# A change to a kernel

A Trainium2 kernel in raw Bass. Each change is traced through the code before it is run; then its result is given, and at the end why.

## The inputs

From the reference program:

~~~python
kernel_name = 'mk_recurrent_d1_jaxref_r4_1ce301'
~~~

The reference program's inputs, by name, type and shape:

~~~text
L0_attn_x: float32 [2, 2048, 256]
L0_attn_W_qkv: float32 [768, 256]
L0_attn_W_proj: float32 [256, 256]
L0_attn_b_proj: float32 [256]
L0_attn_ln_gamma: float32 [256]
L0_attn_ln_beta: float32 [256]
L0_attn_spatial_centers: float32 [256, 2]
L0_ffn_wqkv: float32 [2, 256, 1536]
L0_ffn_q_scale: float32 [2, 64]
L0_ffn_k_scale: float32 [2, 64]
L0_ffn_wo: float32 [2, 512, 256]
L0_ffn_ln_g: float32 [2, 256]
L0_ffn_ln_b: float32 [2, 256]
L0_ffn_w1: float32 [2, 256, 1364]
L0_ffn_b1: float32 [2, 1364]
L0_ffn_w2: float32 [2, 682, 256]
L0_ffn_b2: float32 [2, 256]
~~~

## The kernel

This version passes the check below. Parts that the changes do not touch are left out, as marked.

~~~python
from contextlib import ExitStack
import numpy as np
import concourse.bass as bass
from concourse import mybir
P = 128
F32 = mybir.dt.float32
BF16 = mybir.dt.bfloat16
ALU = mybir.AluOpType
ACT = mybir.ActivationFunctionType
AX = mybir.AxisListType
RMAX = bass.bass_isa.ReduceOp.max
BANK = 512
B, N, D = 2, 2048, 256
T = B * N
HEADS, HD = 16, 16
SCALE = float(HD) ** -0.5
PTS = 256
LN_EPS = 1e-5
CHUNK = 512
NCHUNK = T // CHUNK
JT = CHUNK // P
NMB = 2 * D // P
QC = N // CHUNK
KB = N // P
STEPS = B * QC * KB
GROUPS = B * QC
PARTS = 3
TERM_ROWS = 6 * HD
SHIFT_ROWS = 2
# ... lines 30 to 39 stand in the diff
VW = 32
LAYERS = 2
WINDOW = 128
NWIN = N // WINDOW
LH, LD = 8, 64
COLS = 64
INNER = LH * LD
PAIR = P // LD
NPAIR = LH // PAIR
HID = int(D * 4 * 2 / 3)
HB = 6
FULL = HID // P
REST = HID - FULL * P
SHARED = 2 * FULL
SHARED_ROWS = 64 + REST
PLAIN_SPOT = ((2, 0), (2, 1), (3, 0), (3, 1), (3, 2))
U_WAITS = {0: 2, 2: 3, 3: 4, 4: 6}
# ... lines 57 to 62 left out
BIAS_STRENGTH = 0.1
PV_PLAN = {10: (0, 0, 0), 12: (0, 0, 1), 14: (0, 4, 0), 0: (-1, 4, 1),
           2: (-1, 8, 0), 4: (-1, 8, 1), 6: (-1, 12, 0), 7: (-1, 12, 1)}
HALF = CHUNK // 2
SUMS_STEP = 7
FIRST_STEP = 9
def build(nc, x, wqkT, wvT, wpT, b_proj, gamma, beta, centers, centersT, wqkv, qk_gain, qk_gain_swapped, rotary,
          wo, ln_gain, ln_bias, w1, b1, w2, b2, out):
    xT_dram = nc.dram_tensor("xT_scratch", (2, P, T), F32, kind="Internal").ap()
    q_dram = nc.dram_tensor("q_parts", (HEADS, HD, PARTS, T), BF16, kind="Internal").ap()
    k_dram = nc.dram_tensor("k_parts", (HEADS, HD, PARTS, T), BF16, kind="Internal").ap()
    res_dram = nc.dram_tensor("res_scratch", (T, D), F32, kind="Internal").ap()
    acc_dram = nc.dram_tensor("acc_scratch", (B, HEADS, P, N), F32, kind="Internal").ap()
    with ExitStack() as top:
        def sem(name):
            return top.enter_context(nc.semaphore(name))
        banks = top.enter_context(nc.psum_tensor("banks", [P, 8, BANK], F32))
# ... lines 80 to 86 stand in the diff
        wp_sb = keep("wp_sb", [P, 2, D], F32)
        b1_sb = keep("b1_sb", [P, LAYERS, SHARED + 1], F32)
        b2_sb = keep("b2_sb", [P, LAYERS, 2], F32)
        lng_sb = keep("lng_sb", [P, LAYERS, 2], F32)
        lnb_sb = keep("lnb_sb", [P, LAYERS, 2], F32)
        gains = keep("gains", [P, LAYERS, 4, LD], F32)
        early = ExitStack()
        def sb(name, shape, dt):
            return early.enter_context(nc.sbuf_tensor(name, shape, dt))
        wqk_sb = sb("wqk_sb", [P, 2, 2 * D], F32)
        wv_sb = sb("wv_sb", [P, 2, D], F32)
        gamma_sb = sb("gamma_sb", [P, D], F32)
        beta_sb = sb("beta_sb", [P, D], F32)
        bproj_sb = sb("bproj_sb", [P, D], F32)
        crow = sb("crow", [P, 2, PTS], F32)
        ccol = sb("ccol", [P, 3, 2], F32)
        dist = sb("dist", [P, 3, PTS], F32)
        dtmp = sb("dtmp", [P, 3, PTS], F32)
        bias_exp = sb("bias_exp", [P, 3, PTS], F32)
        dmax = sb("dmax", [P, 8], F32)
        v_all = sb("v_all", [P, T // P, D], F32)
        q_aug = sb("q_aug", [P, B, N], BF16)
        k_aug = sb("k_aug", [P, B, N], BF16)
# ... lines 110 to 116 stand in the diff
        x_in = pb("x_in", [P, 2, JT, D], F32)
        xn = pb("xn", [P, 2, JT, D], F32)
        xn2 = pb("xn2", [P, JT, D], F32)
        xnT = pb("xnT", [P, 2, 2, CHUNK], F32)
        stats = pb("stats", [P, JT, 6], F32)
        total = pb("total", [P, JT, 2], F32)
        between = pb("between", [P, JT], F32)
        mean = pb("mean", [P, 2, JT], F32)
        variances = pb("variances", [P, 2, 2, JT], F32)
        roots = pb("roots", [P, 2, 2, JT], F32)
        rstd = pb("rstd", [P, 2, 2, JT], F32)
        ratio = pb("ratio", [P, 2, JT], F32)
        rest = pb("rest", [P, NMB, CHUNK], F32)
        parts = pb("parts", [P, NMB, PARTS, CHUNK], BF16)
        phase1.close()
        probs = sb("probs", [P, PRING, CHUNK], F32)
        acc_sb = sb("acc_sb", [P, CHUNK], F32)
# ... lines 134 to 159 left out
        uT = flat_pT[:, :, HB * WINDOW:2 * HB * WINDOW].rearrange("p b (j t) -> p b j t", t=WINDOW)
        oT = fb("oT", [P, B, NPAIR, WINDOW])
        fstats = fb("fstats", [P, B, 6])
        fmv = fb("fmv", [P, B, 2])
        hn = fb("hn", [P, B, D])
        hnT = fb("hnT", [P, B, 2, WINDOW])
        yT = fb("yT", [P, B, 2, WINDOW])
        heads_win = fb("heads_win", [P, B, 2, 2, 4, WINDOW])
        heads_T = fb("heads_T", [P, B, 2, WINDOW])
        x_win = fb("x_win", [P, B, D])
        res_win = fb("res_win", [P, B, D])
        silu = fb("silu", [P, B, D])
        s_win = fb("s_win", [P, B, D])
        y_tok = fb("y_tok", [P, B, D])
        wo_sb = fb("wo_sb", [P, LAYERS, NPAIR, D])
        late.close()
        consts_in = sem("consts_in")
# ... lines 177 to 183 stand in the diff
        dist_scale = sem("dist_scale")
        dist_exp = sem("dist_exp")
        bias_ready = sem("bias_ready")
        x_loaded = [sem(f"x_loaded{u}") for u in range(2)]
        wqk_in = sem("wqk_in")
        xnT_seen = sem("xnT_seen")
        parts_seen = sem("parts_seen")
        ln_step = sem("ln_step")
        ln_var = sem("ln_var")
        ln_sqrt = sem("ln_sqrt")
        xn_ready = sem("xn_ready")
        xn2_ready = sem("xn2_ready")
        res_step = sem("res_step")
        res_ready = sem("res_ready")
        res_stored = sem("res_stored")
        xT_done = sem("xT_done")
        xnT_ready = sem("xnT_ready")
        xT_stored = [sem(f"xT_stored{u}") for u in range(2)]
        qk_done = sem("qk_done")
        v_done = sem("v_done")
        v_saved = sem("v_saved")
        part1 = sem("part1")
        rest_ready = sem("rest_ready")
        part2 = sem("part2")
        part3 = sem("part3")
        parts_stored = [sem(f"parts_stored{mb}") for mb in range(NMB)]
        aug_loaded = [sem(f"aug_loaded{b}") for b in range(B)]
        v_copied = sem("v_copied")
        st_ready = sem("st_ready")
        smax_ready = sem("smax_ready")
# ... lines 214 to 219 stand in the diff
        pv_done = sem("pv_done")
        acc_saved = sem("acc_saved")
        acc_stored = sem("acc_stored")
        phase1_end = sem("phase1_end")
        phase2_end = sem("phase2_end")
        ff_weights = sem("ff_weights")
        ff_const = sem("ff_const")
        k_zeroed = sem("k_zeroed")
        v_zeroed = sem("v_zeroed")
        wo_in = sem("wo_in")
        tab_ready = sem("tab_ready")
        tables_in = sem("tables_in")
        x_window = [sem(f"x_window{b}") for b in range(B)]
        final_in = [sem(f"final_in{b}") for b in range(B)]
        qk_ready = sem("qk_ready")
        v_ready = sem("v_ready")
        squares_done = sem("squares_done")
# ... lines 237 to 302 left out
            first = 0 if n == 0 else LH // 2
            return range(first, first + LH // 2)
        def is_final(k):
            return k % ITEMS >= ITEMS - B
        def final_of(i, k):
            return i * B + k % B
        def written_out():
            yield 0, 0, True
            for i in range(NWIN - 1):
                for k in range(1, ITEMS + 1):
                    yield i, k, True
            for k in range(1, ITEMS):
                yield NWIN - 1, k, k < ITEMS - 1
        def chunks(engine):
            with engine.Fori(0, NCHUNK // 2 - 1) as it:
                for u in range(2):
# ... lines 319 to 328 stand in the diff
                yield h, range(FIRST_STEP, FIRST_STEP + STEPS), False
            yield HEADS - 1, range(FIRST_STEP, STEPS + SUMS_STEP + 1), True
        block = top.enter_context(nc.Block())
        NCONST = 4
        AUG_LOADS = 16 * 12
        LN_STEPS = 6
        FF_WEIGHTS = 16 * 12
        @block.sync
        def _(sp):
            xv = x.rearrange("b (c j p) d -> (b c) p j d", p=P, j=JT)
            def load(c, half):
                sp.dma_start(x_in[:, half], xv[c]).then_inc(x_loaded[half], 16)
            for c in range(2):
                load(c, c)
            sp.dma_start(wqk_sb[:], wqkT.rearrange("(k p) e -> p k e", p=P)).then_inc(wqk_in, 16)
            sp.dma_start(wv_sb[:], wvT.rearrange("(k p) e -> p k e", p=P)).then_inc(consts_in, 16)
# ... lines 345 to 360 left out
            def load_aug(h, b):
                for dram, aug, first, single in ((q_dram, q_aug, 0, 0), (k_dram, k_aug, 1, 2)):
# ... lines 363 to 367 left out
            for c, it, u, ahead, ahead2 in chunks(nc.sync):
                if ahead2:
                    after_next = nc.sync.snap((c + 4) % NCHUNK)
                    token = nc.sync.snap(c * CHUNK)
                else:
                    token = c * CHUNK
                rows = [(q_dram if mb < 2 else k_dram)[mb % 2 * (P // HD):(mb % 2 + 1) * (P // HD), :, :,
                                                       bass.ds(token, CHUNK)].rearrange("h d s t -> (h d) s t")
# ... lines 376 to 378 left out
                sp.dma_start(xT_dram[:, :, bass.ds(token, CHUNK)].rearrange("k p t -> p k t"),
                             xnT[:, u]).then_inc(xT_stored[u], 16)
                for mb in range(NMB):
                    if mb == 2:
                        sp.wait_ge(res_ready, c + 1)
                        sp.dma_start(res_dram[bass.ds(token, CHUNK), :].rearrange("(j p) d -> p j d", p=P),
# ... lines 385 to 421 left out
                            sp.dma_start(gains[:, l, k::2, :], src[l].partition_broadcast(P)
                                         ).then_inc(ff_weights, 16)
            def store_sums(h, group):
                b, qc = group // QC, group % QC
                sp.wait_ge(acc_saved, h * GROUPS + (group + 2))
                sp.dma_start(acc_dram[b, bass.ds(h, 1), :, qc * CHUNK:(qc + 1) * CHUNK][0], acc_sb[:]
                             ).then_inc(acc_stored, 16)
            def load_window(w, b):
                sp.dma_start(xT[:, 0, b, :, 1:], xT_dram[:, :, bass.ds(w * WINDOW + b * N, WINDOW)]
                             .rearrange("k p t -> p k t")).then_inc(x_window[b], 16)
            def heads():
                yield 0, 1
                with nc.sync.Fori(1, HEADS - 1) as h:
                    yield h, nc.sync.snap(h + 1)
            for h, next_head in heads():
                for group in range(GROUPS):
# ... lines 438 to 447 stand in the diff
                store_sums(HEADS - 1, group)
                if group == QC - 1:
                    for b in range(B):
                        load_window(0, b)
                    sp.dma_start(tables[:], rotary[0]).then_inc(tables_in, 16)
            for b in range(B):
                sp.wait_ge(aug_loaded[b], AUG_LOADS * HEADS)
            sp.wait_ge(acc_stored, 16 * HEADS * GROUPS + 16)
            sp.wait_ge(phase2_end, 4)
            sp.dma_start(wo_sb[:], wo.rearrange("l (k p) e -> p l k e", p=P)).then_inc(wo_in, 16)
            for b in range(B):
                nc.sync.sem_inc(result_stored[b], 16)
            def load_heads(w, b):
                for f in range(2):
                    src = acc_dram[b, f * 8:(f + 1) * 8, :, bass.ds(w * WINDOW, WINDOW)]
                    src = src.rearrange("h (g s d) t -> h g s d t", g=4, s=2)
# ... lines 464 to 494 left out
                store(NWIN - 1, b)
            for b in range(B):
                sp.wait_ge(result_stored[b], 16 * (NWIN + 1))
                sp.wait_ge(final_in[b], 32 * NWIN)
                sp.wait_ge(x_window[b], 16 * NWIN)
                sp.wait_ge(heads_in[b], 16 * 16 * NWIN)
            sp.wait_ge(tables_in, 16 * (NWIN + 1))
        @block.gpsimd
        def _(pool):
            nc.gpsimd.memset(ident[:], 0.0).then_inc(pool_const, 1)
            pool.wait_ge(pool_const, 1)
            nc.gpsimd.affine_select(out=ident[:], in_=ident[:], compare_op=ALU.not_equal, fill=1.0, base=0,
                                    pattern=[[-1, P]], channel_multiplier=1).then_inc(pool_const, 1)
            nc.gpsimd.memset(v_cur[:], 0.0).then_inc(v_copied, 1)
            pool.wait_ge(v_copied, 1)
            nc.gpsimd.memset(v_cur[:, :, :, HD:VW], 1.0).then_inc(v_copied, 1)
# ... lines 511 to 516 stand in the diff
                for mb in range(NMB):
                    if mb == 1:
                        pool.wait_ge(res_step, 1)
                        pool.wait_ge(xn2_ready, c + 1)
                        nc.gpsimd.tensor_tensor(xn2[:], xn2[:], beta_sb[:].unsqueeze(1).to_broadcast([P, JT, D]),
                                                ALU.add).then_inc(res_ready, 1)
                    pool.wait_ge(part2, c * NMB + (mb + 1))
                    nc.gpsimd.tensor_tensor(parts[:, mb, 2 if mb < 2 else 0], rest[:, mb], parts[:, mb, 1],
                                            ALU.subtract).then_inc(part3, 1)
                if not ahead2 and not ahead:
                    pool.wait_ge(dist_red, 1)
                    nc.gpsimd.partition_all_reduce(dmax[:, 1:2], dmax[:, 0:1], P, RMAX).then_inc(dist_red, 1)
            pool.wait_ge(v_copied, 2)
            pool.wait_ge(v_saved, NCHUNK + 1)
            def copy_values(h, b):
                nc.gpsimd.tensor_copy(v_cur[:, b, :, 0:HD],
                                      v_all[:, b * KB:(b + 1) * KB, bass.ds(h * HD, HD)]).then_inc(v_copied, 1)
            def apply_bias(h, b):
                for kb in range(3):
                    step = b * QC * KB + kb
                    pool.wait_ge(prob_ready, h * STEPS + (step + 2))
                    rows = P if kb < 2 else 1
                    tile = probs[0:rows, step % PRING, 1:PTS + 1]
# ... lines 540 to 554 stand in the diff
                pool.wait_ge(pv_done, h * PVH + 1)
                copy_values(h, 1)
                for group in range(2, QC + 1):
                    split_max(h, group)
                apply_bias(h, 1)
                if next_head is not None:
                    pool.wait_ge(pv_done, h * PVH + (PVH // 2 + 1))
                    copy_values(next_head, 0)
# ... lines 563 to 572 stand in the diff
            nc.gpsimd.memset(half_power[:], -0.5).then_inc(ff_const, 1)
            nc.gpsimd.memset(one[:], 1.0).then_inc(ff_const, 1)
            nc.gpsimd.memset(mask_prev[:], 0.0).then_inc(ff_const, 1)
            nc.gpsimd.memset(mask[:, 0:WINDOW], MASKED).then_inc(ff_const, 1)
            nc.gpsimd.memset(mask[:, WINDOW:], 0.0).then_inc(ff_const, 1)
            pool.wait_ge(ff_const, 8)
            nc.gpsimd.affine_select(out=mask_prev[:], in_=mask_prev[:], compare_op=ALU.is_ge, fill=MASKED, base=0,
                                    pattern=[[1, WINDOW]], channel_multiplier=-1).then_inc(ff_const, 1)
            nc.gpsimd.affine_select(out=mask[:, WINDOW:], in_=mask[:, WINDOW:], compare_op=ALU.is_ge, fill=MASKED,
                                    base=0, pattern=[[-1, WINDOW]], channel_multiplier=1).then_inc(ff_const, 1)
            pool.wait_ge(ff_const, 10)
            def rotary_table(l):
                nc.gpsimd.tensor_tensor(tab[:, l], tables[:], gains[:, l], ALU.mult).then_inc(tab_ready, 1)
            pool.wait_ge(ff_weights, FF_WEIGHTS)
            pool.wait_ge(tables_in, 16)
            for l in range(LAYERS):
                rotary_table(l)
# ... lines 590 to 702 left out
        def _(act):
# ... lines 704 to 707 left out
            def keep_xT(c, u):
                act.wait_ge(xT_done, c + 1)
                nc.scalar.copy(xnT[:, u], banks[:, 0:2, :]).then_inc(xnT_ready, 1)
            def first_part(c, mb):
                act.wait_ge(parts_stored[mb], c * 16 + 16)
                act.wait_ge(qk_done, c * NMB + (mb + 1))
                nc.scalar.copy(parts[:, mb, 0 if mb < 2 else 2], banks[:, 2 + mb, :]).then_inc(part1, 1)
            def second_part(c, mb):
                act.wait_ge(rest_ready, (c + 1) * NMB + (mb + 1))
                nc.scalar.copy(parts[:, mb, 1], rest[:, mb]).then_inc(part2, 1)
# ... lines 718 to 720 left out
            for c, it, u, ahead, ahead2 in chunks(nc.scalar):
                first_part(c, 0)
                first_part(c, 1)
                second_part(c, 0)
                if ahead:
                    act.wait_ge(xT_stored[1 - u], it * 16 + (16 + 16 * u))
                    act.wait_ge(v_done, c + 1)
                    keep_xT(c + 1, 1 - u)
                if not ahead:
                    act.wait_ge(dist_step, 5)
                    nc.scalar.activation(dist[:], dist[:], ACT.Sqrt).then_inc(dist_sqrt, 1)
                second_part(c, 1)
                first_part(c, 2)
                first_part(c, 3)
                second_part(c, 2)
                if ahead2:
                    root(c + 2, u)
                second_part(c, 3)
                act.wait_ge(v_done, c + 2)
# ... lines 740 to 778 stand in the diff
            act.wait_ge(ff_weights, FF_WEIGHTS)
            nc.scalar.sem_inc(y_kept, B)
            def square(i, k, n):
                b = k % B
                act.wait_ge(qk_ready, at(i, k, 2 - n, 2))
                if n == 0:
                    act.wait_ge(q_crossed, at(i, k))
                nc.scalar.activation(squares[:, b, n], banks[:, lanes(b) + n, :], ACT.Square).then_inc(squares_done, 1)
            def keep_v(i, k):
                l, b = parts_of(k)
                act.wait_ge(v_ready, at(i, k))
                act.wait_ge(v_carried, at(i, k))
                nc.scalar.copy(vw[:, l, b, 1], banks[:, lanes(b) + 3, :]).then_inc(v_kept, 1)
            def keep_q(i, k):
                b = k % B
                act.wait_ge(qkT_done, at(i, k))
                nc.scalar.copy(qT[:, b].rearrange("p j (r t) -> p r j t", r=2),
                               banks[:, lanes(b) + 1:lanes(b) + 3, D:2 * D]
                               .rearrange("p r (j t) -> p r j t", t=LD)).then_inc(qT_kept, 1)
            def keep_k(i, k):
# ... lines 799 to 801 left out
                nc.scalar.copy(kT[:, l, b, :, WINDOW:].rearrange("p j (r t) -> p r j t", r=2),
                               banks[:, lanes(b) + 1:lanes(b) + 3, 0:D]
                               .rearrange("p r (j t) -> p r j t", t=LD)).then_inc(kT_kept, 1)
            def exponentials(i, k, n):
                b = k % B
                for p in places(n):
                    act.wait_ge(peaks_done, at(i, k, p + 1, LH))
                    if n == 0:
                        last = nc.scalar.activation(masked[:, b, p, :], masked[:, b, p, :], ACT.Exp,
                                                    bias=npeak[:, b, p:p + 1], scale=-1.0)
                    else:
                        last = nc.scalar.activation(masked[:, b, p, :], masked[:, b, p, :], ACT.Exp,
# ... lines 814 to 816 left out
            def keep_probs(i, k, n):
# ... lines 818 to 820 left out
                nc.scalar.copy(pT[:, b, first:first + LH // 2].rearrange("p h c (r t) -> p r (h c) t", r=2),
                               banks[:, lanes(b) + first // 2:lanes(b) + first // 2 + 2, :]
                               .rearrange("p r (x t) -> p r x t", t=LD)).then_inc(pT_kept, 1)
            def keep_spread(i, k):
                b = k % B
                act.wait_ge(spread_done, at(i, k))
                nc.scalar.copy(oT[:, b], banks[:, lanes(b) + 2, :]).then_inc(spread_kept, 1)
# ... lines 828 to 878 left out
        def _(dve):
            def norm_stats(c, u):
                for j in range(JT):
# ... lines 882 to 898 left out
            def norm_apply(c, u):
                dve.wait_ge(ln_sqrt, c + 1)
                nc.vector.reciprocal(rstd[:, u], roots[:, u]).then_inc(ln_step, 1)
                dve.wait_ge(ln_step, c * LN_STEPS + 5)
                nc.vector.tensor_tensor(ratio[:, u], roots[:, u, 0], rstd[:, u, 1], ALU.mult).then_inc(ln_step, 1)
                for j in range(JT):
                    last = nc.vector.tensor_scalar(xn[:, u, j, :], x_in[:, u, j, :], mean[:, u, j:j + 1],
                                                   rstd[:, u, 0, j:j + 1], ALU.subtract, ALU.mult)
                last.then_inc(xn_ready, 1)
            def residual(c, u):
                dve.wait_ge(res_stored, c * 16 + 16)
                dve.wait_ge(ln_step, c * LN_STEPS + 6)
                dve.wait_ge(xn_ready, c + 1)
                for j in range(JT):
                    last = nc.vector.scalar_tensor_tensor(xn2[:, j, :], xn[:, u, j, :], ratio[:, u, j:j + 1],
                                                          gamma_sb[:], ALU.mult, ALU.mult)
                last.then_inc(xn2_ready, 1)
            def split_rest(c, mb):
                dve.wait_ge(part1, c * NMB + (mb + 1))
# ... lines 918 to 925 stand in the diff
                norm_variance(u, u)
                norm_apply(u, u)
            dve.wait_ge(consts_in, 16 * NCONST)
            for c, it, u, ahead, ahead2 in chunks(nc.vector):
                split_rest(c, 0)
                residual(c, u)
                if not ahead:
                    dve.wait_ge(dist_step, 3)
                    nc.vector.tensor_tensor(dist[:], dist[:], dtmp[:], ALU.add).then_inc(dist_step, 2)
                split_rest(c, 1)
                if ahead2:
                    dve.wait_ge(x_loaded[u], it * 16 + 32)
                    norm_stats(c + 2, u)
                split_rest(c, 2)
                if ahead2:
                    norm_variance(c + 2, u)
# ... lines 942 to 948 left out
                elif ahead:
                    dve.wait_ge(dist_in, 16 * 5)
                    for kb in range(3):
                        nc.vector.tensor_scalar(dist[:, kb, :], crow[:, 0, :], ccol[:, kb, 0:1], None, ALU.subtract)
                        last = nc.vector.tensor_scalar(dtmp[:, kb, :], crow[:, 1, :], ccol[:, kb, 1:2], None,
                                                       ALU.subtract)
                    last.then_inc(dist_step, 1)
                    dve.wait_ge(dist_step, 1)
                    nc.vector.tensor_tensor(dist[:], dist[:], dist[:], ALU.mult).then_inc(dist_step, 1)
                    nc.vector.tensor_tensor(dtmp[:], dtmp[:], dtmp[:], ALU.mult).then_inc(dist_step, 1)
            def max_pair(h, t):
                group, q, half = t // (PAIRS // GROUPS), (t // 2) % QC, t % 2
                if t % (PAIRS // GROUPS) == 0 and h * GROUPS + group >= 2:
                    dve.wait_ge(max_step, 2 * (h * GROUPS + group - 2) + 1)
                dve.wait_ge(smax_ready, h * PAIRS + (t + 1))
                nc.vector.tensor_reduce(pair_max[:, group % 2, q, half:half + 1],
                                        banks[:, 4 + 2 * (t % 2):6 + 2 * (t % 2), :],
                                        AX.XY, ALU.max).then_inc(smax_read, 1)
            def first_shift():
                dve.wait_ge(smax_read, PAIRS // GROUPS + 2)
# ... lines 969 to 981 stand in the diff
                                    ALU.mult).then_inc(dist_step, 1)
            dve.wait_ge(dist_step, 7)
            nc.vector.reciprocal(dmax[:, 5:6], dmax[:, 2:3]).then_inc(dist_step, 1)
            dve.wait_ge(dist_step, 8)
            nc.vector.tensor_tensor(dmax[:, 4:5], dmax[:, 5:6], dmax[:, 3:4], ALU.mult).then_inc(dist_scale, 1)
            for t in range(PAIRS // GROUPS, LEAD // 2):
                max_pair(0, t)
            dve.wait_ge(dist_exp, 1)
            nc.vector.memset(bias_exp[0:1, 0, :], 1.0).then_inc(bias_ready, 1)
# ... lines 991 to 1000 stand in the diff
            dve.wait_ge(ff_const, 10)
            dve.wait_ge(ff_weights, FF_WEIGHTS)
            nc.vector.sem_inc(sum_ready, B)
            nc.vector.sem_inc(x2_ready, B)
            H2 = LD // 2
            def cross(i, k, n, crossed_done):
                l, b = parts_of(k)
                if n == 1:
                    dve.wait_ge(tab_ready, i * LAYERS + (LAYERS * (k // ITEMS) + l + 1))
                if n == 1:
                    dve.wait_ge(squares_done, at(i, k, 1, 2))
                else:
                    dve.wait_ge(qk_ready, at(i, k, 2, 2))
                qk = banks[:, lanes(b) + n, :].rearrange("p (h d) -> p h d", d=LD)
                cos, sin = tab[:, l, 2 * n, :], tab[:, l, 2 * n + 1, :]
                cr = crossed[:, b, n].rearrange("p (h d) -> p h d", d=LD)
# ... lines 1017 to 1024 left out
            def turn_q(i, k):
                b = k % B
                dve.wait_ge(q_crossed, at(i, k))
                for n in range(2):
                    cols = slice(n * INNER // 2, (n + 1) * INNER // 2)
                    nc.vector.tensor_tensor(turned[:, b, 0, cols], turned[:, b, 0, cols], crossed[:, b, 0, cols],
# ... lines 1031 to 1096 left out
            def gate(i, k, part):
# ... lines 1098 to 1100 left out
                for j in range(2 * part, 2 * part + 2):
                    rows, column, (bank, place_) = (P, j, PLAIN_SPOT[j]) if j < FULL else (REST, SHARED, (1, 1))
                    nc.vector.scalar_tensor_tensor(
                        uT[0:rows, b, j], banks[0:rows, lanes(b) + bank, place_ * P:(place_ + 1) * P],
# ... lines 1105 to 1178 left out
        def _(pe):
            pe.wait_ge(pool_const, 2)
            nc.tensor.sem_inc(v_done, 1)
            def transpose_x(c, u):
                pe.wait_ge(xn_ready, c + 1)
                for k in range(2):
                    for j in range(JT):
                        last = nc.tensor.transpose(banks[:, k, j * P:(j + 1) * P], xn[:, u, j, k * P:(k + 1) * P],
                                                   ident[:])
# ... lines 1188 to 1197 left out
            for c, it, u, ahead, ahead2 in chunks(nc.tensor):
# ... lines 1199 to 1204 left out
                project_qk(c, u, 3)
                pe.wait_ge(v_saved, c + 1)
                for j in range(JT):
                    for k in range(2):
                        last = nc.tensor.matmul(banks[:, 6 + j // 2, (j % 2) * D:(j % 2 + 1) * D],
                                                xnT[:, u, k, j * P:(j + 1) * P], wv_sb[:, k, :],
                                                start=(k == 0), stop=(k == 1))
                last.then_inc(v_done, 1)
            pe.wait_ge(rest_ready, NMB * (NCHUNK + 1))
            pe.wait_ge(v_saved, NCHUNK + 1)
            def max_tile(before, t):
                pair, b, q, kq = t // 2, (t // (QC * KB)) % B, (t // (N // BANK)) % KB, t % (N // BANK)
                if t % 2 == 0:
                    pe.wait_ge(smax_read, before + (pair + 1))
                for m in range(0, P, CT):
                    last = nc.tensor.matmul(banks[m:m + CT, 4 + t % 4, :],
                                            q_aug[0:TERM_ROWS, b, q * P + m:q * P + m + CT],
# ... lines 1222 to 1255 stand in the diff
            def weighted(h, group, first, half):
                b = group // QC
                if first == 0 and half == 0:
                    pe.wait_ge(acc_saved, h * GROUPS + (group + 1))
                    pe.wait_ge(v_copied, h * 2 + (3 + b))
                    if group % QC == 0:
                        pe.wait_ge(bias_done, h * 6 + (b * 3 + 3))
                if half == 0:
                    pe.wait_ge(prob_ready, h * STEPS + (group * KB + first + 5))
                cols = slice(half * HALF, (half + 1) * HALF)
                for g in range(4):
                    last = nc.tensor.matmul(banks[CT * g:CT * g + VW, 3, cols], v_cur[:, b, first + g, :],
                                            probs[:, (group * KB + first + g) % PRING, cols],
                                            start=(first == 0 and half == 0), stop=(first == KB - 4),
                                            skip_group_check=True)
# ... lines 1271 to 1280 stand in the diff
                for step in steps:
                    group, kb = step // KB, step % KB
                    if not (ends and step >= STEPS):
                        scores_to_exp(h, step)
                    ago, first, half = PV_PLAN.get(kb, (-2 * GROUPS, 0, 0))
                    if group + ago >= 0:
                        weighted(h, group + ago, first, half)
                    pair = (step + LEAD) // 2
                    if step % 2 == 1 and not (ends and pair >= PAIRS):
                        if pair == PAIRS // 2:
                            pe.wait_ge(aug_loaded[1], h * AUG_LOADS + AUG_LOADS)
                        if pair == PAIRS:
# ... lines 1293 to 1300 stand in the diff
            pe.wait_ge(acc_saved, HEADS * GROUPS + 1)
            pe.wait_ge(smax_read, HEADS * PAIRS + 2)
            pe.wait_ge(ff_const, 10)
            pe.wait_ge(ff_weights, FF_WEIGHTS)
            def in_halves(out, stationary, moving, start, stop):
                cols = stationary.shape[-1]
                for first in range(0, cols, COLS):
                    size = min(COLS, cols - first)
                    last = nc.tensor.matmul(out[first:first + size], stationary[:, first:first + size], moving,
                                            start=start, stop=stop)
                return last
            def project(i, k, n):
                l, b = parts_of(k)
                if n == 1:
                    if l == 0:
                        pe.wait_ge(x_window[b], i * 16 + (16 * (k // ITEMS) + 16))
# ... lines 1317 to 1333 left out
            def turn_rows(b, at_col, tile):
                for r in range(2):
                    rows = slice(r * LD, (r + 1) * LD)
                    last = nc.tensor.transpose(banks[:, lanes(b) + 1 + r, at_col:at_col + LD],
                                               tile[rows], ident[rows, rows])
# ... lines 1339 to 1370 left out
            def transpose_probs(i, k, n):
# ... lines 1372 to 1374 left out
                for p in places(n):
                    for c in range(2):
                        col = ((p - first) * 2 + c) * LD
                        for r in range(2):
                            rows = slice(r * LD, (r + 1) * LD)
                            last = nc.tensor.transpose(banks[:, lanes(b) + first // 2 + r, col:col + LD],
                                                       masked[rows, b, p, c * P:(c + 1) * P], ident[rows, rows])
                last.then_inc(pT_done, 1)
            def spread_sums(i, k):
# ... lines 1384 to 1386 left out
                for j in range(NPAIR):
                    last = nc.tensor.transpose(banks[:, lanes(b) + 2, j * P:(j + 1) * P],
                                               oT[:, b, j, :], ident[:])
# ... lines 1390 to 1419 left out
            def transpose_normed(i, k):
                b = k % B
                pe.wait_ge(hn_ready, at(i, k))
                for f in range(2):
                    for r in range(2):
                        rows = slice(r * LD, (r + 1) * LD)
                        last = nc.tensor.transpose(banks[:, lanes(b) + 1 + 2 * r, D + f * LD:D + (f + 1) * LD],
                                                   hn[rows, b, f * P:(f + 1) * P], ident[rows, rows])
                last.then_inc(hnT_done, 1)
            def hidden(i, k, chunks):
                l, b = parts_of(k)
                pe.wait_ge(hnT_kept, at(i, k))
                for c in chunks:
                    bank, place_ = PLAIN_SPOT[c] if c < FULL else ((c - FULL) // 4, (c - FULL) % 4)
                    width = P if c < SHARED else SHARED_ROWS
                    for f in range(2):
                        last = in_halves(banks[0:width, lanes(b) + bank, place_ * P:(place_ + 1) * P],
# ... lines 1437 to 1457 left out
            def transpose_y(i, k):
                b = k % B
                pe.wait_ge(x2_ready, at(i, k + B))
                for f in range(2):
                    last = nc.tensor.transpose(banks[:, lanes(b) + 2, f * P:(f + 1) * P], yT[:, b, f, :], ident[:])
# ... lines 1463 to 1560 left out
~~~

## The check

Each version is built for the chip and then run in the instruction-level simulator with its race detector on. The run must end, and the outputs must be finite and agree with the reference within bounds. A version can fail by a data race, a semaphore race, a deadlock, NaN or inf, wrong values, a read of memory that it has not written, or a refusal by the build. The simulator fills memory that was never written with NaN and refuses most reads of bytes that still belong to an earlier tile.

## Change 1, to the kernel above

~~~diff
--- before.py
+++ after.py
@@ -30,10 +30,9 @@
 CT = 32
 AUG = TERM_ROWS + SHIFT_ROWS
 LEAD = KB + 10
-MSTEP = 13
+TURN = 32
 PRING = 16
 SRING = 3
-ST_USES = STEPS + GROUPS
 PAIRS = STEPS // 2
 PV_USES = KB // 4 * 2
 PVH = GROUPS * PV_USES
@@ -80,7 +79,6 @@
         def keep(name, shape, dt):
             return top.enter_context(nc.sbuf_tensor(name, shape, dt))
         ident = keep("ident", [P, P], F32)
-        identb = keep("identb", [P, P], BF16)
         wqkv_sb = keep("wqkv_sb", [P, LAYERS, 2, 3 * INNER], F32)
         w1_sb = keep("w1_sb", [P, LAYERS, 2, HIDDEN_COLS], F32)
         w2_sb = keep("w2_sb", [P, LAYERS, HB, D], F32)
@@ -110,7 +108,8 @@
         v_cur = sb("v_cur", [P, B, KB, VW], F32)
         pair_max = sb("pair_max", [P, 2, QC, 2], F32)
         row_max = sb("row_max", [P, QC], F32)
-        shift = sb("shift", [P, QC, SHIFT_ROWS], BF16)
+        shift = sb("shift", [P, QC, TURN], BF16)
+        shift_rows = sb("shift_rows", [P, QC, TURN], BF16)
         phase1 = ExitStack()
         def pb(name, shape, dt):
             return phase1.enter_context(nc.sbuf_tensor(name, shape, dt))
@@ -177,7 +176,7 @@
         dist_in = sem("dist_in")
         pool_const = sem("pool_const")
         minus_set = sem("minus_set")
-        identb_set = sem("identb_set")
+        shift_zeroed = sem("shift_zeroed")
         dist_step = sem("dist_step")
         dist_sqrt = sem("dist_sqrt")
         dist_red = sem("dist_red")
@@ -214,6 +213,7 @@
         smax_read = sem("smax_read")
         max_step = sem("max_step")
         shift_ready = sem("shift_ready")
+        shift_turned = sem("shift_turned")
         shift_saved = sem("shift_saved")
         prob_ready = sem("prob_ready")
         bias_done = sem("bias_done")
@@ -319,10 +319,8 @@
                     yield it * 2 + u, it, u, True, True
             for u in range(2):
                 yield NCHUNK - 2 + u, NCHUNK // 2 - 1, u, u == 0, False
-        def ring(h, use):
-            return (h * ST_USES + use) % SRING
-        def use_of(step):
-            return step + (step + KB - MSTEP - 1) // KB
+        def ring(h, step):
+            return (h * STEPS + step) % SRING
         def turns():
             yield 0, range(FIRST_STEP), False
             for h in range(HEADS - 1):
@@ -438,10 +436,10 @@
                     if isinstance(h, int):
                         load_weights(group)
                     if group == QC - 1:
-                        sp.wait_ge(st_ready, h * ST_USES + (STEPS // 2 + GROUPS // 2 + 1))
+                        sp.wait_ge(st_ready, h * STEPS + STEPS // 2)
                         load_aug(next_head, 0)
                     if group == GROUPS - 1:
-                        sp.wait_ge(st_ready, h * ST_USES + (ST_USES + 1))
+                        sp.wait_ge(st_ready, h * STEPS + STEPS)
                         load_aug(next_head, 1)
                     store_sums(h, group)
             for group in range(GROUPS):
@@ -511,6 +509,8 @@
             pool.wait_ge(v_copied, 2)
             nc.gpsimd.memset(k_aug[TERM_ROWS:AUG], -1.0).then_inc(minus_set, 1)
             pool.wait_ge(minus_set, 1)
+            nc.gpsimd.memset(shift[:], 0.0).then_inc(shift_zeroed, 1)
+            pool.wait_ge(shift_zeroed, 1)
             pool.wait_ge(consts_in, 16 * NCONST)
             nc.gpsimd.tensor_tensor(beta_sb[:], beta_sb[:], bproj_sb[:], ALU.add).then_inc(res_step, 1)
             for c, it, u, ahead, ahead2 in chunks(nc.gpsimd):
@@ -540,15 +540,21 @@
                     nc.gpsimd.tensor_tensor(tile, tile, bias_exp[0:rows, kb, :], ALU.mult).then_inc(bias_done, 1)
             def split_max(h, group):
                 pool.wait_ge(smax_read, h * PAIRS + ((group + 1) * (PAIRS // GROUPS) + 2))
-                pool.wait_ge(shift_saved, h * GROUPS + group)
-                for q in range(QC):
-                    last = nc.gpsimd.tensor_scalar(row_max[:, q:q + 1], pair_max[:, group % 2, q, 0:1],
-                                                   pair_max[:, group % 2, q, 1:2], None, ALU.max)
-                last.then_inc(max_step, 1)
+                nc.gpsimd.tensor_tensor(row_max[:], pair_max[:, group % 2, :, 0], pair_max[:, group % 2, :, 1],
+                                        ALU.max).then_inc(max_step, 1)
                 pool.wait_ge(max_step, h * (2 * GROUPS) + (2 * group + 1))
                 nc.gpsimd.tensor_copy(shift[:, :, 0], row_max[:]).then_inc(max_step, 1)
                 pool.wait_ge(max_step, h * (2 * GROUPS) + (2 * group + 2))
                 nc.gpsimd.tensor_tensor(shift[:, :, 1], row_max[:], shift[:, :, 0], ALU.subtract).then_inc(shift_ready, 1)
+                save_shift(h, group)
+            def save_shift(h, group):
+                b, qc = (group // QC) % B, group % QC
+                cols = q_aug[TERM_ROWS:AUG, b, qc * CHUNK:(qc + 1) * CHUNK].rearrange("s (j g c) -> s j g c", j=JT,
+                                                                                      c=TURN)
+                pool.wait_ge(shift_turned, h * GROUPS + (group + 1))
+                for g in range(P // TURN):
+                    last = nc.gpsimd.tensor_copy(cols[:, :, g, :], shift_rows[g * TURN:g * TURN + SHIFT_ROWS])
+                last.then_inc(shift_saved, 1)
             def serve_head(h, next_head):
                 apply_bias(h, 0)
                 split_max(h, 1)
@@ -563,10 +569,12 @@
                 for group in range(QC + 1, GROUPS + (next_head is not None)):
                     split_max(h, group)
             copy_values(0, 0)
+            save_shift(0, 0)
             pool.wait_ge(bias_ready, 1)
             for h in range(HEADS):
                 serve_head(h, h + 1 if h + 1 < HEADS else None)
             pool.wait_ge(bias_done, HEADS * 6)
+            pool.wait_ge(shift_saved, HEADS * GROUPS)
             nc.gpsimd.memset(xT[:, 1], 0.0).then_inc(ff_const, 1)
             nc.gpsimd.memset(xT[:, 0, :, :, 0:1], 0.0).then_inc(ff_const, 1)
             nc.gpsimd.memset(x1T[:], 0.0).then_inc(ff_const, 1)
@@ -740,39 +748,29 @@
                 nc.scalar.copy(v_all[:, bass.ds(c * JT, JT), :],
                                banks[:, 6:8, :].rearrange("p a (j d) -> p (a j) d", d=D)).then_inc(v_saved, 1)
             act.wait_ge(phase1_end, 1)
-            def save_shift(group, bank):
-                b, qc = (group // QC) % B, group % QC
-                nc.scalar.copy(q_aug[TERM_ROWS:AUG, b, qc * CHUNK:(qc + 1) * CHUNK],
-                               banks[TERM_ROWS:AUG, bank, 0:CHUNK // 2].bitcast(BF16)).then_inc(shift_saved, 1)
             def save_sums(h, group):
                 act.wait_ge(pv_done, h * PVH + ((group + 1) * PV_USES + 1))
                 act.wait_ge(acc_stored, (h * GROUPS + group) * 16 + 16)
                 nc.scalar.copy(acc_sb[:], banks[:, 3, :]).then_inc(acc_saved, 1)
             nc.scalar.sem_inc(prob_ready, 1)
             nc.scalar.sem_inc(acc_saved, 1)
-            act.wait_ge(st_ready, 1)
-            save_shift(0, 0)
             act.wait_ge(dist_scale, 1)
             nc.scalar.activation(bias_exp[:], dist[:], ACT.Exp, scale=dmax[:, 4:5]).then_inc(dist_exp, 1)
             for h, steps, ends in turns():
                 for step in steps:
-                    group, kb, use = step // KB, step % KB, use_of(step)
+                    group, kb = step // KB, step % KB
                     if ends and step >= STEPS:
                         if step == STEPS + SUMS_STEP:
                             save_sums(h, group - 1)
                         continue
-                    act.wait_ge(st_ready, h * ST_USES + (use + 2 - (ends and step > STEPS - KB + MSTEP)))
+                    act.wait_ge(st_ready, h * STEPS + (step + 1))
                     act.wait_ge(pv_done, h * PVH + (1 if step < PRING else (step - PRING) // 4 * 2 + 3))
-                    nc.scalar.activation(probs[:, step % PRING, :], banks[:, ring(h, use), :], ACT.Exp,
+                    nc.scalar.activation(probs[:, step % PRING, :], banks[:, ring(h, step), :], ACT.Exp,
                                          scale=SCALE).then_inc(prob_ready, 1)
-                    if kb == MSTEP and not (ends and group + 1 == GROUPS):
-                        act.wait_ge(st_ready, h * ST_USES + (use + 3))
-                        save_shift(group + 1, ring(h, use + 1))
                     if kb == SUMS_STEP and group > 0:
                         save_sums(h, group - 1)
             act.wait_ge(acc_saved, HEADS * GROUPS + 1)
             act.wait_ge(prob_ready, HEADS * STEPS + 1)
-            act.wait_ge(shift_saved, HEADS * GROUPS)
             nc.scalar.sem_inc(phase2_end, 1)
             act.wait_ge(phase2_end, 4)
             act.wait_ge(ff_const, 10)
@@ -918,8 +916,6 @@
                 nc.vector.tensor_tensor(rest[:, mb], banks[:, 2 + mb, :], parts[:, mb, 0 if mb < 2 else 2],
                                         ALU.subtract).then_inc(rest_ready, 1)
             nc.vector.sem_inc(rest_ready, NMB)
-            dve.wait_ge(pool_const, 2)
-            nc.vector.tensor_copy(identb[:], ident[:]).then_inc(identb_set, 1)
             for u in range(2):
                 dve.wait_ge(x_loaded[u], 16)
                 norm_stats(u, u)
@@ -969,13 +965,21 @@
                 nc.vector.tensor_tensor(row_max[:], pair_max[:, 0, :, 0], pair_max[:, 0, :, 1], ALU.max
                                         ).then_inc(max_step, 1)
                 dve.wait_ge(max_step, 1)
+                dve.wait_ge(shift_zeroed, 1)
                 nc.vector.tensor_copy(shift[:, :, 0], row_max[:]).then_inc(max_step, 1)
                 dve.wait_ge(max_step, 2)
                 nc.vector.tensor_tensor(shift[:, :, 1], row_max[:], shift[:, :, 0], ALU.subtract).then_inc(shift_ready, 1)
+            def turn_shift(h, group):
+                dve.wait_ge(shift_ready, h * GROUPS + (group + 1))
+                if h * GROUPS + group > 0:
+                    dve.wait_ge(shift_saved, h * GROUPS + group)
+                nc.vector.transpose(shift_rows[:].rearrange("p j c -> p (j c)"),
+                                    shift[:].rearrange("p j c -> p (j c)")).then_inc(shift_turned, 1)
             nc.vector.sem_inc(smax_read, 2)
             for t in range(PAIRS // GROUPS):
                 max_pair(0, t)
             first_shift()
+            turn_shift(0, 0)
             dve.wait_ge(dist_red, 2)
             nc.vector.tensor_scalar(dmax[:, 2:3], dmax[:, 1:2], DIST_MIN, None, ALU.max).then_inc(dist_step, 1)
             nc.vector.tensor_scalar(dmax[:, 3:4], dmax[:, 1:2], DIST_MIN, -BIAS_STRENGTH, ALU.is_gt,
@@ -991,10 +995,12 @@
             for h, steps, ends in turns():
                 for step in steps:
                     tile = step + LEAD
-                    if ends and tile >= STEPS:
+                    if tile % 2 == 0 or ends and tile > STEPS + 1:
                         continue
-                    if tile % 2 == 1:
+                    if not (ends and tile >= STEPS):
                         max_pair(h, tile // 2)
+                    if tile // 2 % (PAIRS // GROUPS) == 0:
+                        turn_shift(h, tile // 2 // (PAIRS // GROUPS) - 1)
             dve.wait_ge(smax_read, HEADS * PAIRS + 2)
             nc.vector.sem_inc(phase2_end, 1)
             dve.wait_ge(phase2_end, 4)
@@ -1222,34 +1228,15 @@
                                             k_aug[0:TERM_ROWS, b, kq * BANK:(kq + 1) * BANK], start=True, stop=True)
                 if t % 2 == 1:
                     last.then_inc(smax_ready, 1)
-            def bank_free(h, use):
-                if h * ST_USES + use < SRING:
-                    return
-                if use < SRING:
-                    h, use = h - 1, use + ST_USES
-                group, kb = divmod(use - SRING, KB + 1)
-                if kb == MSTEP + 1:
-                    pe.wait_ge(shift_saved, h * GROUPS + (group + 2))
-                else:
-                    pe.wait_ge(prob_ready, h * STEPS + (group * KB + kb - (kb > MSTEP) + 2))
-            def shift_rows(h, group, use):
-                pe.wait_ge(shift_ready, h * GROUPS + (group + 1))
-                bank_free(h, use)
-                if h == 0 and group == 0:
-                    pe.wait_ge(identb_set, 1)
-                for j in range(JT):
-                    last = nc.tensor.transpose(
-                        banks[TERM_ROWS:AUG, ring(h, use), j * P // 2:(j + 1) * P // 2].bitcast(BF16),
-                        shift[:, j, :], identb[:])
-                last.then_inc(st_ready, 1)
             def scores_to_exp(h, step):
-                group, kb, use = step // KB, step % KB, use_of(step)
+                group, kb = step // KB, step % KB
                 b, qc = (group // QC) % B, group % QC
                 if kb == 0:
                     pe.wait_ge(shift_saved, h * GROUPS + (group + 1))
-                bank_free(h, use)
+                if h * STEPS + step >= SRING:
+                    pe.wait_ge(prob_ready, h * STEPS + (step - SRING + 2))
                 for m in range(0, P, CT):
-                    last = nc.tensor.matmul(banks[m:m + CT, ring(h, use), :],
+                    last = nc.tensor.matmul(banks[m:m + CT, ring(h, step), :],
                                             k_aug[0:AUG, b, kb * P + m:kb * P + m + CT],
                                             q_aug[0:AUG, b, qc * CHUNK:(qc + 1) * CHUNK], start=True, stop=True)
                 last.then_inc(st_ready, 1)
@@ -1271,10 +1258,7 @@
                 last.then_inc(pv_done, 1)
             nc.tensor.sem_inc(pv_done, 1)
             pe.wait_ge(aug_loaded[0], AUG_LOADS)
-            for t in range(KB):
-                max_tile(0, t)
-            shift_rows(0, 0, 0)
-            for t in range(KB, LEAD):
+            for t in range(LEAD):
                 max_tile(0, t)
             pe.wait_ge(minus_set, 1)
             for h, steps, ends in turns():
@@ -1293,8 +1277,6 @@
                             pe.wait_ge(aug_loaded[0], h * AUG_LOADS + 2 * AUG_LOADS)
                         for t in (2 * pair, 2 * pair + 1):
                             max_tile(h * PAIRS, t)
-                    if kb == MSTEP and not (ends and group + 1 >= GROUPS):
-                        shift_rows(h, group + 1, use_of(step) + 1)
             pe.wait_ge(pv_done, HEADS * PVH + 1)
             nc.tensor.sem_inc(phase2_end, 1)
             pe.wait_ge(prob_ready, HEADS * STEPS + 1)
~~~

### Trace

1. Hunks in order.
- Constants: `MSTEP`, `ST_USES` go; `TURN = 32` comes.
- `identb` removed. `shift` widens to [P, QC, 32] bf16; new `shift_rows`, same shape.
- Semaphores: `identb_set` becomes `shift_zeroed`; `shift_turned` added.
- `ring` is indexed by step; `use_of` removed.
- SP: the `st_ready` thresholds before `load_aug` are recounted.
- Pool: memset of `shift`; `split_max` loses its `shift_saved` wait, uses one `tensor_tensor` max, and calls a new `save_shift` (`shift_rows` into `q_aug[96:98]`); `save_shift(0, 0)` up front; final `shift_saved` wait.
- ACT: `save_shift` and its waits removed; `st_ready` recounted.
- DVE: `identb` copy and `pool_const` wait removed; `shift_zeroed` wait; new `turn_shift`; loop rewritten.
- PE: `bank_free` and `shift_rows` removed; a direct `prob_ready` wait; `max_tile` runs over `range(LEAD)`.

2. Numbers. QC 4, KB 16, STEPS 128, GROUPS 8, PAIRS 64, `PAIRS // GROUPS` 8, LEAD 26, TERM_ROWS 96, AUG 98, PVH 64. `turns()` gives h 0 steps 0..8, then steps 9..136 for h 0..14, then steps 9..135 with `ends` for h 15.

3. Layout. The Trainium skill (VectorE: DVE Perf Modes) states that the DVE transposes 32×32 blocks independently. So `shift_rows[32g+s, j, c] = shift[32g+c, j, s]`. The copy puts it at column j·128+g·32+c of row 96+s, the query's own column. Shapes are [2, 4, 32] on both sides. Columns 2..31 of `shift` come from the memset, ordered by `dve.wait_ge(shift_zeroed, 1)`, so nothing unwritten is read.

4. `st_ready` and the ring. Step s of head h is now increment h·128+s+1, which ACT waits for. SP's h·128+64 is step 63, the last reader of b=0; h·128+128 is step 127. Global step G uses bank G%3, last read by the Exp of G−3, which brings `prob_ready` to G−1 with its initial 1. The wait `step - SRING + 2` equals G−1. The counts agree.

5. When `turn_shift` fires. Odd tiles with `tile // 2 % 8 == 0` are 33, 49, 65, and so on, at steps 7, 23, 39, with group `tile // 2 // 8 - 1` = 1, 2, 3. Tile 145 (step 119) gives group 8, the next head's group 0; tile 161 (step 135) gives group 9. For h 15, steps start at tile 35; tile 129 gives pair 64, group 7, with `max_pair` skipped; later tiles are skipped. With `turn_shift(0, 0)` the global index n = h·8+group runs 0..127 once each. Pool's `save_shift` also runs 128 times, matching `HEADS * GROUPS`.

6. Cycle? `turn_shift` n comes after `max_pair` of pair 8(n+1)+8. It needs `shift_ready` n+1, which needs `smax_read` 8(n+1)+2, given eight pairs earlier. PE issues pair 16 at step 7, and waits `shift_saved` 2 only at step 16. On Pool, h 0: `apply_bias(0, 0)` needs Exp steps 0..2, then `split_max(0, 1)` blocks on turn 1, which needs PE step 7; `weighted` first appears at step 10. `split_max(h, 4)` blocks until PE step 55, while `apply_bias(h, 1)` needs steps 64..66 and follows it; step 64 needs save 4. The initial stretch: `max_tile` pairs 0..12 need `smax_read` up to 13; DVE passes `turn_shift(0, 0)` on its own `shift_ready`, then waits `dist_red` 2, which Pool gives before `save_shift(0, 0)`. The prefix closes without a cycle.

7. Buffer `shift`. Write n+1 on Pool against transpose n: Pool's `save_shift` n waited `shift_turned` n+1 before `split_max` n+1 was issued. Transpose n waits `shift_ready` n+1. Ordered both ways.

8. Buffer `shift_rows`. Transpose n waits `shift_saved` n, raised by the last copy of save n−1. The four copies are independent of each other, and the increment rides on the last.

9. `row_max`. The dropped `shift_saved` wait guarded the rewrite against the previous subtract, which reads `row_max`. Chain now: subtract n increments `shift_ready` n+1, the transpose waits on it and increments `shift_turned` n+1, Pool waits on that before max n+1. The same chain covers DVE's `first_shift`.

10. `q_aug[96:98]`. Save n writes (b, qc) columns last read by the scores of group n−8. Chain: `shift_turned` n+1 follows `max_pair` 8n+16 on DVE, which waited `smax_ready` of a matmul issued at step 16n+7−16. The Trainium skill (PSUM — Partial Sum Buffer) states matmuls complete in program order, so group n−8 is finished. Readers wait `shift_saved` n+1 at kb 0. The rows `load_aug` writes are in left-out lines 363 to 367.

11. Removed waits. DVE's `pool_const` wait served only the `identb` copy among printed lines. ACT's final `shift_saved` wait moves to Pool, before its phase end. The last transpose is covered by save 127. Bank 0 at step 0 was earlier first touched by `shift_rows(0, 0, 0)` with `bank_free` returning at once; PE still has the `rest_ready` and `v_saved` waits ahead of it. The memset of `shift` is in the `early` scope, outside the phase1 alias.

12. Legality of the new Pool max. `nc.gpsimd.tensor_tensor(row_max[:], pair_max[:, group % 2, :, 0], pair_max[:, group % 2, :, 1], ALU.max)` has SBUF fp32 operands starting at partition 0. Does Pool accept max in a two-tensor instruction? The passing code ran this exact form on DVE in `first_shift`, but on Pool spelled it as four `tensor_scalar` instructions with a pointer scalar, a costlier form. Printed Pool `tensor_tensor` lines use only add, subtract and mult. The skill's GPSIMD engine-selection table lists elementwise max on GPSIMD as slow, not as forbidden. No printed rule settles it; the question stays open as a build risk.

13. Legality of the Pool copy. Input partitions 32g..32g+1, output partitions 96..97. For g 0, 1, 2 the source lies with cores 0, 2, 4 and the destination with core 6. The Trainium skill (GPSIMD Engine Reference) states that in ordinary elementwise work each core works on its own 16 partitions. It also speaks of a Pool instruction reading partitions another core wrote, and it gives no refusal for differing start partitions. Starts are 0, 32, 64, 96, quadrant-aligned. This is the first Pool copy here that moves partitions, so it is a second build risk.

14. Weighing. Counts, orderings and layout all close on printed lines; no race, cycle or unwritten read was followed to a failure. What remains are two new Pool instruction forms. Neither is shown illegal, but the four-instruction workaround in the passing code points to a restriction on two-tensor max on Pool, and the partition-moving copy adds to that risk. A refusal would be met at build, before anything runs. The forecast is a refusal by the build, most likely at the `ALU.max` `tensor_tensor` in `split_max`, held with moderate confidence; if both forms are accepted, the version should pass.

Verdict before the run: the build refuses it (chance of passing: 42 in 100).

### Result

The version was refused by the build.

~~~text
AssertionError: tensor_tensor on nc.gpsimd: max with in0 dt.float32, in1 dt.float32 and out dt.float32 has no Pool-engine datapath: with a floating-point out the Pool engine runs only pow, or add, subtract and mult on floating-point inputs (neuron-cc: NCC_IBIR766 "the Pool engine only supports pow/add/subtract/mult for float TensorTensor", or NCC_IXCG966 / NCC_IXCG083 when in0 is a 32- or 64-bit integer); use nc.vector.tensor_tensor
  line 500, in build: @block.gpsimd
  line 575, in _: serve_head(h, h + 1 if h + 1 < HEADS else None)
  line 560, in serve_head: split_max(h, 1)
  line 543, in split_max: nc.gpsimd.tensor_tensor(row_max[:], pair_max[:, group % 2, :, 0], pair_max[:, group % 2, :, 1],
~~~

## Trying a fix

Step 12 found this fault. The refusal names `max` with `in0`, `in1` and `out` all float32, which are `pair_max` and `row_max` in `split_max`, reached through `split_max(h, 1)`. A repair must keep the maximum on Pool through its already accepted `tensor_scalar` form.

~~~diff
--- before.py
+++ after.py
@@ -541,6 +541,8 @@
             def split_max(h, group):
                 pool.wait_ge(smax_read, h * PAIRS + ((group + 1) * (PAIRS // GROUPS) + 2))
-                nc.gpsimd.tensor_tensor(row_max[:], pair_max[:, group % 2, :, 0], pair_max[:, group % 2, :, 1],
-                                        ALU.max).then_inc(max_step, 1)
+                for q in range(QC):
+                    last = nc.gpsimd.tensor_scalar(row_max[:, q:q + 1], pair_max[:, group % 2, q, 0:1],
+                                                   pair_max[:, group % 2, q, 1:2], None, ALU.max)
+                last.then_inc(max_step, 1)
                 pool.wait_ge(max_step, h * (2 * GROUPS) + (2 * group + 1))
                 nc.gpsimd.tensor_copy(shift[:, :, 0], row_max[:]).then_inc(max_step, 1)
~~~

The four instructions are those of the passing version, and one increment on the last keeps every `max_step` count. The removed `shift_saved` wait stays unnecessary, since `save_shift` waits for the transpose. `save_shift(0, 0)` stands before the refused call, so the builder already accepted its partition-moving copies. The DVE and PE blocks were probably not built yet; the transpose form and the simulator's view of the four copies are the remaining risks, and a pass is likelier than not. Chance of passing: 80 in 100.

The patched version failed with a data race.

~~~text
RaceCondition: Serialization hazard (Pool instruction with Q7 core 6 writing SBUF partitions 96-111 then Pool instruction with Q7 core 0 writing SBUF partitions 96-111): the earlier instruction is Pool instruction #55 and engine Pool is only synchronized with Pool instructions through #47 when the current instruction issues; two Q7 cores both reading, or both writing, the same 16 SBUF partitions at the same time can corrupt data and hang the Pool engine (seen on trn2 hardware). Make the Pool engine wait for the earlier instruction's completion before it issues the current one.
Earlier instruction:
I-860 :  PL TensorCopy wait:S[v_saved]>=9 out=[dt.float32@v_cur_set:[[1024, 128], [32, 16], [1, 16]]] in=[dt.float32@v_all_set:[[8192, 128], [256, 16], [1, 16]]]  update:S[v_copied]++1
Current instruction:
[cut]
~~~

### A second try, on top of the first

The first fault is gone and one it hid shows. Earlier instruction #55, I-860, is `copy_values(0, 0)`: it writes `v_cur` from partition 0, so core 6 writes partitions 96-111. The message is cut after "Current instruction:", but `save_shift(0, 0)` comes next and writes `q_aug[TERM_ROWS:AUG]`, where an operand starting at 96 uses core 0. Its `shift_turned` wait follows only DVE's `first_shift`, so Pool is known finished only through #47. The change's Pool `save_shift` sets this off. A repair needs completion waits on both sides. `v_copied` is 3 after two memsets and this copy. Later saves are covered before by `shift_ready`, through `shift_turned`. After a save, `copy_values(h, 1)` waits only for `pv_done`, the same slip reversed; a `shift_saved` wait inside `save_shift` mends every caller.

~~~diff
--- before.py
+++ after.py
@@ -558,4 +558,5 @@
                     last = nc.gpsimd.tensor_copy(cols[:, :, g, :], shift_rows[g * TURN:g * TURN + SHIFT_ROWS])
                 last.then_inc(shift_saved, 1)
+                pool.wait_ge(shift_saved, h * GROUPS + (group + 1))
             def serve_head(h, next_head):
                 apply_bias(h, 0)
@@ -572,4 +573,5 @@
                     split_max(h, group)
             copy_values(0, 0)
+            pool.wait_ge(v_copied, 3)
             save_shift(0, 0)
             pool.wait_ge(bias_ready, 1)
~~~

Both waits are for Pool's own issued work, so neither can close a cycle. Save n raises `shift_saved` to n + 1, exactly the awaited count, also when group 8 stands for the next head's group 0. The four copies inside a save all start at 96 on the output and use core 0. Faults in the DVE transpose or a later ordering could still be hidden, since the run stopped at the first save; a pass is likelier than not. Chance of passing: 77 in 100.

The patched version passed the check.

The pass confirms the four `tensor_scalar` instructions and the two Pool waits together; no run tested either wait alone, and the patched version was not run on a chip. The patch cures both faults and keeps the DVE transpose route. It gives up the single maximum instruction, and Pool now waits for each save to complete before it goes on. Try 1's "must keep the maximum on Pool" is too strong: the refusal message offers `nc.vector.tensor_tensor`.

## Why change 1 failed

The deciding rule for the refusal comes from the message: with a floating-point output, a Pool `tensor_tensor` runs only pow, add, subtract and mult. The same maximum stands in the passing kernel in `first_shift`, protected there by the engine, `nc.vector.tensor_tensor`; Pool itself was protected by using `tensor_scalar`. The engine-selection table cited in step 12 lists elementwise max on GPSIMD as slower, not as unavailable; for a two-tensor float max the message disagrees with it.

The refusal hid a second fault. In a Pool compute instruction the Q7 cores are counted from the operand's start partition, and two cores must not both write, or both read, the same 16 partitions at once. Program order on Pool does not keep them apart; a completion wait does. Before the change ACT copied the shift rows into `q_aug`, so no Pool instruction in that path started at partition 96. The `memset` of `k_aug` does, and it has such waits on both sides, `v_copied` and `minus_set`.

On a chip. The build refuses this version, so no program exists and nothing reaches a chip.

The trace in hindsight. Step 12 decided the refusal, by inference from the passing code's four `tensor_scalar` instructions rather than from a stated rule; the message supplies the rule.

Step 13 missed the second fault. It assigns the cores wrongly: they are counted from each operand's start partition, so these two-partition operands fall to core 0, not to cores 0, 2, 4 and 6. It looked at the copy's legality and never at its order against Pool's neighbouring full-height instructions. The copy form itself is accepted. Step 14's statement that nothing but two instruction forms remained, and the forecast that the version should pass once both were accepted, did not hold: the first try met a data race.

Steps 6 and 10 miscount a pair index. `turn_shift` n, for n from 1 to 126 (for 127 that `max_pair` is skipped, as step 5 says), follows `max_pair` of pair 8n+8 (tile 33, pair 16, for n = 1), not 8n+16, and the `smax_read` count 8(n+1)+2 comes from pair 8n+7, one pair earlier, not eight. The step number 16n+7−16 in step 10 is right, and its ordering still holds.

Step 8's single increment on the last of four copies stands in the patched version, which passed. Step 10 rested on the left-out `load_aug` lines and step 6 partly on left-out DVE lines; the pass met no race or deadlock there.

To carry over. When a change puts a float `tensor_tensor` on `nc.gpsimd`, check its ALU op against pow, add, subtract and mult; max belongs on `nc.vector.tensor_tensor` or, on Pool, in `tensor_scalar` with a pointer scalar as here. When it adds a Pool instruction whose operand starts above partition 0, count the cores from that start. Where a Pool instruction before or after it reads or writes the same 16 partitions, in the same direction, through another core, look for a completion wait between the two.
